# A change to a kernel

A Trainium2 kernel in raw Bass. Each change is traced through the code before it is run; then its result is given, and at the end why.

## The inputs

The reference program's inputs, by name, type and shape:

~~~text
x: float32 [4, 512, 512]
ctx_2048: float32 [4, 512, 512]
L0_ffn_attn_norm_w: float32 [512]
L0_ffn_q_w: float32 [2048, 512]
L0_ffn_k_w: float32 [512, 512]
L0_ffn_v_w: float32 [512, 512]
L0_ffn_o_w: float32 [512, 2048]
L0_ffn_q_norm_w: float32 [128]
L0_ffn_k_norm_w: float32 [128]
L0_ffn_ffn_norm_w: float32 [512]
L0_ffn_gate_w: float32 [8, 512]
L0_ffn_wg: float32 [8, 352, 512]
L0_ffn_wu: float32 [8, 352, 512]
L0_ffn_wd: float32 [8, 512, 352]
~~~

## The kernel

This version passes the check below. Parts that the changes do not touch are left out, as marked.

~~~python
import concourse.bass as bass
from concourse import mybir
from contextlib import ExitStack
F32 = mybir.dt.float32
F32R = mybir.dt.float32r
BF16 = mybir.dt.bfloat16
U32 = mybir.dt.uint32
I32 = mybir.dt.int32
ALU = mybir.AluOpType
ACT = mybir.ActivationFunctionType
AX = mybir.AxisListType
B, S, D = 4, 512, 512
P = 128
NT = B * S // P
TT = S // P
KC = D // P
HD = 128
HQ, HKV = 16, 4
G = HQ // HKV
E, I = 8, 352
# ... lines 21 to 29 left out
ROW = D + 3
RMS, W1, W2 = D, D + 1, D + 2
class Steps:
    def __init__(self, engine, sem, base=0):
        self.engine, self.sem, self.base, self.n = engine, sem, base, 0
    def done(self, ins):
        self.n += 1
        ins.then_inc(self.sem, 1)
    def wait(self):
        self.engine.wait_ge(self.sem, self.base + self.n)
    def chain(self, ins):
        self.done(ins)
        self.wait()
def rsqrt(nc, chain, out, x, t, u):
    chain(nc.vector.tensor_scalar(u.bitcast(U32), x.bitcast(U32), 1, None, ALU.logical_shift_right))
    chain(nc.vector.tensor_scalar(out.bitcast(I32), u.bitcast(I32), -1.0, RSQRT_MAGIC, ALU.mult, ALU.add))
# ... lines 46 to 49 left out
def build(nc, x, ctxT, w_attn, wqkvo, qn, kn, cos, sin, w_ffn, gate, wexp, ident_d, mask_d, dispf_d, disph_d, out):
    with ExitStack() as ctx:
        ident = ctx.enter_context(nc.sbuf_tensor("ident", [P, P], F32))
        logits = ctx.enter_context(nc.sbuf_tensor("logits", [P, NT, E], F32))
        wx_dram = nc.dram_tensor("wx_scratch", (E, 2, P, ECOLS), F32, kind="Internal").ap()
        row_dram = nc.dram_tensor("row_scratch", (B * S, ROW), F32, kind="Internal").ap()
        wcolf, extra = ctx.enter_context(nc.sbuf_tensor("wcolf", [P, KC], F32)), ctx.enter_context(nc.sbuf_tensor("extra", [P, NT, 3], F32))
        last_acc = ctx.enter_context(nc.sbuf_tensor("last_acc", [P, TT, D], F32))
# ... lines 58 to 61 left out
        ecum = ctx.enter_context(nc.sbuf_tensor("ecum", [P, E], I32))
        gu_in, dn_in = ([ctx.enter_context(nc.semaphore(f"{n}{i}")) for i in range(RING_WE)] for n in ("gu_in", "dn_in"))
        def load_expert(sp, e, down):
            for a in range(2):
                at = (e % RING_WE * 2 + a) * ECOLS
                if down:
                    sp.dma_start(we[:, at + KC * GU:at + ECOLS].bitcast(F32), wx_dram[e, a, :, KC * GU:ECOLS]).then_inc(dn_in[e % RING_WE], 16)
                else:
                    sp.dma_start(we[:, at:at + KC * GU].bitcast(F32), wx_dram[e, a, :, 0:KC * GU]).then_inc(gu_in[e % RING_WE], 16)
        idg, ids, eoff, eneed = (ctx.enter_context(nc.sbuf_tensor(n, [P, NTP], I32)) for n in ("idg", "ids", "eoff", "eneed"))
        first, second = (ctx.enter_context(nc.sbuf_tensor(n, [P, NTP], F32)) for n in ("first", "second"))
        xg = [ctx.enter_context(nc.sbuf_tensor(f"xg{i}", [P, ROW], F32)) for i in range(NG)]
        x_in = [ctx.enter_context(nc.semaphore(f"xg_in{i}")) for i in range(NG)]
        moe(nc, dispf_d, disph_d, load_expert, we, gu_in, dn_in, ident, logits, idg, ids, first, second, eoff, eneed, ecum, extra, xg, x_in, last_acc,
# ... lines 76 to 134 left out
ECOLS = KC * GU + IC * D
PIECES = [(k * GU + u * I, I, k) for k in range(KC) for u in range(2)] + [(KC * GU + n * IP, IP, None) for n in range(IC * D // IP)]
NPIECE = E * len(PIECES)
RING_E = 2
NIT = B * HKV
# ... lines 140 to 143 left out
RAW = ([("q", j, c) for j in range(3) for c in range(6)] + [("o", 0, c) for c in range(G)] + [("q", 3, c) for c in range(6)]
# ... lines 145 to 148 left out
def need(engine, sem, count):
    if count > 0:
        engine.wait_ge(sem, count)
def units(it, h, place):
    b, g = divmod(it, HKV)
    slot = (h, place)
    if b + 1 < B:
# ... lines 156 to 158 left out
    for kind, i in FILL.get(slot, ()):
        if (kind != "o" or it) and (it + 1 < NIT or kind in "ou"):
            yield kind, i
    if b + 1 < B:
# ... lines 163 to 173 left out
def mixer(nc, x, ctxT, w_attn, wqkvo, wexp, wx_dram, qn, kn, cos, sin, w_ffn, gate_d, ident_d, mask_d, ident, logits, wcolf, extra, last_acc,
          x2_saved, hid_added, row_dram, out):
    with ExitStack() as ctx:
        def sb(name, shape, dt=F32):
            return ctx.enter_context(nc.sbuf_tensor(name, shape, dt))
        def sem(name):
            return ctx.enter_context(nc.semaphore(name))
# ... lines 181 to 185 left out
        QS = [S - j * P for j in range(TT)]
        PT_AT = [sum(QS[:j]) for j in range(TT)]
        ws_dram = nc.dram_tensor("ws_scratch", (HKV, 2, P, NCH * CH), F32, kind="Internal").ap()
        identb, mask, mask_sb = sb("identb", [P, P], BF16), sb("mask", [P, P], BF16), sb("mask_sb", [P, P])
        tab = {(n, f): sb(f"tab_{n}_{f}", [P, TT, HD]) for n in "qk" for f in "cs"}
        wcol, gate = sb("wcol", [P, KC]), sb("gate", [P, KC, E])
        r2, hms = sb("r2", [P, NT]), sb("hms", [P, NT])
        acc = [last_acc] + [sb(f"acc{i}", [P, TT, D]) for i in range(1, RING_X)]
# ... lines 194 to 197 left out
        hT = [sb(f"hT_{n}", [P, KC, S], F32R) for n in ("hi", "lo")]
        rot = [sb(f"rot{i}", [P, R]) for i in range(2)]
        r = sb("r", [P, TT, R])
        qT = [sb(f"qT_{n}", [P, G, S], F32R) for n in ("hi", "lo")]
        kT = [[sb(f"kT{i}_{n}", [P, S], F32R) for n in ("hi", "lo")] for i in range(2)]
# ... lines 203 to 205 left out
        aT = [sb(f"aT_{n}", [P, RING_A, S], F32R) for n in ("hi", "lo")]
# ... lines 207 to 211 left out
        cb = sb("cb", [P, KC, S])
        camax, camaxall, cinv, cscale = (sb(n, [P, NB]) for n in ("camax", "camaxall", "cinv", "cscale"))
        xw = [sb(f"xw{i}", [P, D]) for i in range(2)]
        xm = sb("xm", [P, D])
# ... lines 216 to 218 left out
        first_rows = [xw[0][:, :], xw[1][:, :], prob[0][:, 0:D], prob[0][:, D:2 * D]]
# ... lines 220 to 230 left out
        bank = [ctx.enter_context(nc.psum_tensor(f"bank{i}", [P, S], F32)) for i in range(8)]
# ... lines 232 to 283 left out
        def _(sp):
            def load_x(f):
# ... lines 286 to 290 left out
                for t in range(TT):
                    sp.dma_start(acc[f % RING_X][:, t, :], x[f * S + t * P:f * S + (t + 1) * P, :]).then_inc(x_in[t], 16)
# ... lines 293 to 297 left out
            def load_raw(n):
                kind, j, c = RAW[n]
# ... lines 300 to 305 left out
                sp.dma_start(stage[n % RING_W], wqkvo[j, c if kind == "q" else QKV + c, :, :]).then_inc(stage_in[n % RING_W], 16)
            def load_exp(m):
# ... lines 308 to 312 left out
                e, (at, cols, _) = m // len(PIECES), PIECES[m % len(PIECES)]
                sp.dma_start(stage[n % RING_W][:, 0:cols], wexp[e, :, at:at + cols]).then_inc(stage_in[n % RING_W], 16)
            def save_exp(m):
                e, (at, cols, _) = m // len(PIECES), PIECES[m % len(PIECES)]
                sp.wait_ge(exp_hi, m + 1)
                sp.dma_start(wx_dram[e, 0, :, at:at + cols], ehi[m % RING_E][:, 0:cols].bitcast(F32)).then_inc(ehi_saved[m % RING_E], 16)
                sp.wait_ge(exp_lo, m + 1)
                sp.dma_start(wx_dram[e, 1, :, at:at + cols], stage[(NRAW + m) % RING_W][:, 0:cols]).then_inc(elo_saved[(NRAW + m) % RING_W], 16)
# ... lines 321 to 345 left out
            def save_x1(f):
                for t in range(TT):
                    sp.wait_ge(x1_ready, TT * f + t + 1)
                    sp.dma_start(out[f * S + t * P:f * S + (t + 1) * P, :], acc[f % RING_X][:, t, :]).then_inc(x1_saved, 16)
            def save_x2(rb):
                sp.wait_ge(o_added, TT * HKV * (rb + 1))
                sp.dma_start(row_dram[rb * S:(rb + 1) * S, 0:D].rearrange("(t p) d -> p t d", p=P), acc[rb % RING_X][:, :, :]).then_inc(x2_saved, 16)
# ... lines 353 to 366 left out
            for it in range(NIT):
# ... lines 368 to 370 left out
                if g == 0 and 1 <= b and b + 1 < B:
# ... lines 372 to 386 left out
                for h in range(G):
                    for place in range(1, 4):
                        for kind, m in units(it, h, place):
                            if kind == "ew":
# ... lines 391 to 393 left out
                        if (h, place) == (0, 3) and g == 2 and b + 1 < B:
                            save_x1(b + 1)
                            if b + 2 < B:
# ... lines 397 to 408 left out
            save_x2(B - 1)
            sp.wait_ge(x1_saved, 16 * TT * B)
# ... lines 411 to 415 left out
        def _(pool):
            def column_maxima(f):
                pool.wait_ge(camax_done, KC * (f + 1))
                nc.gpsimd.partition_all_reduce(camaxall[:, :], camax[:, :], P, bass.bass_isa.ReduceOp.max).then_inc(callmax_done, 1)
            def add_hidden(b):
                pool.wait_ge(x1_saved, 16 * TT * (b + 1))
                pool.wait_ge(o_added, TT * HKV * (b + 1))
                pool.dma_start(out[b * S:(b + 1) * S, :].rearrange("(t p) d -> p t d", p=P), acc[b % RING_X][:, :, :], accum_op=ALU.add).then_inc(hid_added, 16)
# ... lines 424 to 445 left out
            def normalise(it, h, q):
                pool.wait_ge(inverted, 16 * it + 4 * h + q + 1)
                p = prob[(G * it + h) % (LAG + 1)][:, P_AT[q]:P_AT[q] + KEYS[q]]
                nc.gpsimd.tensor_tensor(p, p, rtotal[:, 4 * h + q:4 * h + q + 1].broadcast_to([P, KEYS[q]]), ALU.mult).then_inc(prob_ready, 1)
            def tables():
# ... lines 451 to 460 left out
                for n in "qk":
                    for a in range(2):
                        sl = slice(a * H, (a + 1) * H)
                        other = hrow[n][:, 0:H] if a else wneg[n]
                        nc.gpsimd.tensor_tensor(tab[n, "c"][:, :, sl], c3, hrow[n][:, sl].unsqueeze(1).broadcast_to([P, TT, H]), ALU.mult).then_inc(table_step, 1)
                        nc.gpsimd.tensor_tensor(tab[n, "s"][:, :, sl], s3, other.unsqueeze(1).broadcast_to([P, TT, H]), ALU.mult).then_inc(table_step, 1)
# ... lines 467 to 472 left out
            for it in range(NIT):
# ... lines 474 to 477 left out
                for h in range(G):
                    normalise(it, h, 0)
                    normalise(it, h, 1)
                    for kind, i in units(it, h, 1):
                        if kind in work:
                            work[kind](i)
                    normalise(it, h, 2)
                    for place in (2, 3):
                        for kind, i in units(it, h, place):
                            if kind in work:
                                work[kind](i)
        @block.tensor
        def _(pe):
# ... lines 491 to 539 left out
            def last_transposes(t):
# ... lines 541 to 544 left out
                for k in range(KC):
                    last = nc.tensor.transpose(bank[AUX + t][:, k * P:(k + 1) * P], acc[(B - 1) % RING_X][:, t, k * P:(k + 1) * P], ident[:, :])
                last.then_inc(rt_done, 1)
            def last_route(t):
# ... lines 549 to 551 left out
                for k in range(KC):
                    last = nc.tensor.matmul(bank[PV][:, t * E:(t + 1) * E], r[:, t, k * P:(k + 1) * P], gate[:, k, :], start=(k == 0), stop=(k == KC - 1))
                last.then_inc(rl_done, 1)
            def route(rb, t):
                pe.wait_ge(tok_ready, TT * rb + t + 1)
                pe.wait_ge(gate_ready, 1)
                for k in range(KC):
                    last = nc.tensor.matmul(bank[AUX][:, 0:E], xT[:, k, :], gate[:, k, :], start=(k == 0), stop=(k == KC - 1))
# ... lines 560 to 582 left out
            def transpose_qk(j, i):
# ... lines 584 to 589 left out
                if i == 2 and j:
                    b, g = divmod(it, HKV)
                    if g == 1 and b + 1 < B:
                        pe.wait_ge(x1_ready, TT * (b + 1) + 3)
                    if g == 2 and b + 1 < B:
# ... lines 595 to 599 left out
                at = G * HD if i == 0 else (i - 1) * HD
                for t in range(TT):
                    last = nc.tensor.transpose(bank[TR[i]][:, t * P:(t + 1) * P], r[:, t, at:at + HD], ident[:, :])
# ... lines 603 to 620 left out
            def values(s, j):
# ... lines 622 to 627 left out
                nc.tensor.matmul(bank[PV][:, j * P:S], v[it % (LAG + 1)][:, j, :], pT[:, PT_AT[j]:PT_AT[j] + QS[j]],
# ... lines 629 to 659 left out
            for it in range(NIT):
# ... lines 661 to 665 left out
                def fill(h, place):
                    for kind, i in units(it, h, place):
                        if kind in work:
                            work[kind](i)
# ... lines 670 to 710 left out
        def _(act):
# ... lines 712 to 726 left out
            def dequantise_rows(f, t):
                act.wait_ge(xr_ready, TT * f + t + 1)
                row, back = (xw[t % 2], ascale[t % 2]) if f else (first_rows[t], ascale_all[:, t, :])
                for k in range(KC):
                    sl = slice(k * P, (k + 1) * P)
                    last = nc.scalar.activation(row[:, sl], row[:, sl], ACT.Copy, scale=back[:, k:k + 1])
                last.then_inc(xd_ready, 1)
            def copy_xT(f, t):
# ... lines 735 to 739 left out
                nc.scalar.activation(xT[:, :, :].rearrange("p k n -> p (k n)") if f else r[:, t, 0:D], tr_bank(f, t)[:, :], ACT.Copy).then_inc(xT_ready, 1)
# ... lines 741 to 787 left out
            def square_rows(rb, t):
                act.wait_ge(o_added, TT * (HKV * (rb + 1) - 1) + t + 1)
                act.wait_ge(xt_done, TT * min(rb + 3, B))
# ... lines 791 to 794 left out
            def last_copy(t):
                act.wait_ge(rt_done, NT - TT + t + 1)
                act.wait_ge(qk_tr, (G + 1) * NIT)
                nc.scalar.activation(r[:, t, 0:D], bank[AUX + t][:, :], ACT.Copy).then_inc(tok_ready, 1)
# ... lines 799 to 842 left out
            for dst, src in ((ident[:, :], ident_d), (wcol[:, :], w_attn), (cos_sb, cos), (sin_sb, sin),
                             (hrow["q"], qn.rearrange("(a d) -> a d", a=1).broadcast_to([P, HD])),
                             (hrow["k"], kn.rearrange("(a d) -> a d", a=1).broadcast_to([P, HD]))):
# ... lines 846 to 881 left out
            for it in range(NIT):
# ... lines 883 to 890 left out
                def fill(h, place):
                    for kind, i in units(it, h, place):
                        if kind in work:
                            work[kind](i)
# ... lines 895 to 915 left out
            square_rows(B - 1, 0)
            last_copy(0)
            square_rows(B - 1, 1)
            last_copy(1)
            square_rows(B - 1, 2)
            square_rows(B - 1, 3)
# ... lines 922 to 924 left out
        def _(dve):
            own = Steps(dve, dve_own)
            def rows_stats(f, t):
                dve.wait_ge(x_in[t], 16 * (f + 1))
                own.done(nc.vector.bn_stats(stats[:, t, :], acc[f % RING_X][:, t, :]))
            def rows_norm(f):
                own.wait()
                for t in range(TT):
                    own.done(nc.vector.bn_aggr(mv[:, t, :], stats[:, t, :]))
                own.wait()
# ... lines 935 to 938 left out
            def row_scales(f, t):
# ... lines 940 to 945 left out
                own.done(nc.vector.tensor_scalar(ascale[t % 2][:, :], a, -1.0 / FP8_MAX, None, ALU.mult))
            def first_scales():
# ... lines 948 to 950 left out
                own.done(nc.vector.tensor_scalar(ascale_all[:, :, :], amax_all[:, :, :], -1.0 / FP8_MAX, None, ALU.mult))
            def first_row_maxima(t):
                dve.wait_ge(xhat_ready, t + 1)
                own.done(nc.vector.tensor_reduce(amax_all[:, t, :], first_rows[t].rearrange("p (k d) -> p k d", d=P), AX.X, ALU.max, apply_absolute_value=True))
# ... lines 955 to 958 left out
            def first_spread():
# ... lines 960 to 962 left out
                nc.vector.tensor_copy(cmb[:, :], cmx[:, :].broadcast_to([NB, P])).then_inc(cm_spread, 1)
# ... lines 964 to 996 left out
            def add_product(f, t):
# ... lines 998 to 1002 left out
                own.done(nc.vector.bn_stats(stats2[:, t, :], a))
            def sum_norm(f):
                own.wait()
                for t in range(TT):
                    own.done(nc.vector.bn_aggr(mv2[:, t, :], stats2[:, t, :]))
                own.wait()
# ... lines 1009 to 1015 left out
            def hidden_norm(f):
                rows = slice(f * TT, (f + 1) * TT)
                own.done(nc.vector.tensor_scalar(hms[:, rows], ms[:, :], 0.5e-6, None, ALU.mult))
                rsqrt(nc, own.chain, r2[:, rows], ms[:, :], t1[:, :], t2[:, :])
                dve.sem_inc(r2_ready, 1)
# ... lines 1021 to 1048 left out
            def route_norm(rb):
                dve.wait_ge(squared, TT * (rb + 1))
                rows = slice(rb * TT, (rb + 1) * TT)
                own.chain(nc.vector.tensor_scalar(rms_in[:, :], rms_in[:, :], 1.0 / D, 1e-6, ALU.mult, ALU.add))
                rsqrt(nc, own.chain, rms[:, rows], rms_in[:, :], t1[:, :], t2[:, :])
                dve.sem_inc(rms_ready, 1)
            def keep_logits(rb, t):
                n = TT * rb + t
                dve.wait_ge(rl_done, n + 1)
                nc.vector.tensor_scalar(logits[:, n, :], bank[AUX][:, 0:E], extra[:, n, 0:1], None, ALU.mult).then_inc(lg_ready, 1)
            def rotate(j, t, kv):
                n, at, heads, name = (kv_bank(j, t)[:, 0:HD], G * HD, 1, "k") if kv else (q_bank(j, t)[:, :], 0, G, "q")
# ... lines 1061 to 1073 left out
                o = r[:, t, at:at + heads * HD].rearrange("p (h d) -> p h d", h=heads)
                o2 = rot[t % 2][:, at:at + heads * HD].rearrange("p (h d) -> p h d", h=heads)
                c, s = tab[name, "c"][:, t, :], tab[name, "s"][:, t, :]
                nc.vector.tensor_tensor(o, src, c.unsqueeze(1).broadcast_to([P, heads, HD]), ALU.mult)
                nc.vector.tensor_tensor(o2[:, :, 0:H], src[:, :, H:HD], s[:, 0:H].unsqueeze(1).broadcast_to([P, heads, H]), ALU.mult)
                last = nc.vector.tensor_tensor(o2[:, :, H:HD], src[:, :, 0:H], s[:, H:HD].unsqueeze(1).broadcast_to([P, heads, H]), ALU.mult)
# ... lines 1080 to 1082 left out
            def start_norms(j):
                b = j // HKV
                flat, u = ssum[:, :, :].rearrange("p t h -> p (t h)"), n1[:, :]
                own.chain(nc.vector.scalar_tensor_tensor(ssum[:, :, :], ssum[:, :, :], 0.5 / HD,
                                                         hms[:, b * TT:(b + 1) * TT].unsqueeze(2).broadcast_to([P, TT, G + 1]), ALU.mult, ALU.add))
                own.chain(nc.vector.tensor_scalar(u.bitcast(U32), flat.bitcast(U32), 1, None, ALU.logical_shift_right))
                nc.vector.tensor_scalar(rn[:, :, :].rearrange("p t h -> p (t h)").bitcast(I32), u.bitcast(I32), -1.0,
                                        RSQRT_MAGIC - 2.0 ** 22, ALU.mult, ALU.add).then_inc(norm_seed, 1)
            def first_norms():
# ... lines 1092 to 1097 left out
                dve.sem_inc(norm_done, 1)
            def apply_norms(j):
# ... lines 1100 to 1102 left out
                nc.vector.tensor_tensor(k, k, rn[:, :, G:G + 1].broadcast_to([P, TT, HD]), ALU.mult).then_inc(k_ready, 1)
# ... lines 1104 to 1138 left out
            own.wait()
# ... lines 1140 to 1159 left out
            nc.vector.tensor_tensor(gate[:, :, :], gate[:, :, :], wcolf[:, :].unsqueeze(2).broadcast_to([P, KC, E]), ALU.mult).then_inc(gate_ready, 1)
# ... lines 1161 to 1173 left out
            for it in range(NIT):
# ... lines 1175 to 1179 left out
                        "xr": lambda t: round_rows(b + 1, t), "cm": lambda _: ctx_maxima(b + 1), "cs": lambda _: ctx_scales(b + 1),
                        "cr": lambda k: round_ctx(b + 1, k), "xp": lambda t: add_product(b + 1, t), "yn": lambda _: sum_norm(b + 1),
                        "yr": lambda _: hidden_norm(b + 1), "ht": lambda t: lo_h(b + 1, t),
                        "rn": lambda _: route_norm(b - 1), "rl": lambda t: keep_logits(b - 1, t),
                        "wq": lambda c: lo_qkv(it + 2, c), "wo": lambda c: lo_o(it - 1, c), "ew": lo_exp}
                def fill(h, place):
                    for kind, i in units(it, h, place):
                        if kind in work:
                            work[kind](i)
                for h in range(G):
                    s = G * it + h - LAG
                    maxima(it, h, 0)
                    maxima(it, h, 1)
                    invert(it, h, 0)
                    invert(it, h, 1)
                    maxima(it, h, 2)
                    fill(h, 1)
                    invert(it, h, 2)
                    maxima(it, h, 3)
                    fill(h, 2)
                    invert(it, h, 3)
                    if s >= 0:
                        lo_attn(s)
                    fill(h, 3)
            for s in range(G * NIT - LAG, G * NIT):
                lo_attn(s)
            for t in range(TT):
                add_output(NIT - 1, t)
            route_norm(B - 1)
            dve.wait_ge(rl_done, NT)
            nc.vector.tensor_tensor(logits[:, NT - TT:NT, :], bank[PV][:, 0:TT * E].rearrange("p (t e) -> p t e", e=E),
                                    rms[:, NT - TT:NT].unsqueeze(2).broadcast_to([P, TT, E]), ALU.mult).then_inc(lg_ready, TT)
            dve.wait_ge(lg_ready, NT)
NTILE = B * S * 2 // P + E - 1
NTP = 40
RING_WE = 4
# ... lines 1216 to 1222 stand in the diff
    with ExitStack() as ctx:
        def sb(name, shape, dt=F32):
            return ctx.enter_context(nc.sbuf_tensor(name, shape, dt))
        def sem(name):
            return ctx.enter_context(nc.semaphore(name))
        half, ws = [sb(f"half{i}", [P, 1]) for i in range(2)], [sb(f"ws{i}", [P, 1]) for i in range(2)]
        xT = [[sb(f"xT{i}_{n}", [P, KC, P], F32R) for i in range(2)] for n in ("hi", "lo")]
        sg = [sb(f"sg{i}", [P, I]) for i in range(2)]
        h = [sb(f"hh{i}", [P, IP]) for i in range(2)]
        hT = [[sb(f"hT2_{i}_{n}", [P, IC, P], F32R) for i in range(2)] for n in ("hi", "lo")]
        y = [sb(f"y{i}", [P, D]) for i in range(3)]
        xtr = ctx.enter_context(nc.psum_tensor("xtr", [P, D], F32))
# ... lines 1235 to 1241 stand in the diff
        half_ready, ws_ready = sem("half_ready"), sem("ws_ready")
        pos, tot, rps = gu[0][0][:, 0:E * NT], gu[0][1][:, 0:E], htr[:, 0:2 * NTP]
        JT = 2 * NT
        dispf, disph = sb("dispf", [P, DISPF_COLS]), sb("disph", [P, DISPH_COLS // 2])
        onesb = sb("onesb", [P, P], BF16)
        top, den = sb("rtop", [P, NT]), sb("den", [P, NT])
        best, key = [sb(f"best{c}", [P, NT]) for c in range(2)], sb("key", [P, NT])
        prob, rest, eq = sb("rprob", [P, NT, E]), sb("rest", [P, NT, E]), sb("eq", [P, NT, E])
        c1, c2 = sb("c1", [P, NT, E]), sb("c2", [P, NT, E])
        chT, incl, excl = sb("chT", [P, E * NT], BF16), sb("incl", [P, E * NT], BF16), sb("excl", [P, E * NT], BF16)
        nt, cum, base, one8 = sb("nt", [P, E]), sb("cum", [P, E]), sb("tbase", [P, E]), sb("one8", [P, E])
        slot = sb("slot", [P, E * NT])
        sl, hi = sb("sl", [P, JT]), sb("hi", [P, JT])
        hib, lob = sb("hib", [P, JT], BF16), sb("lob", [P, JT], BF16)
        spare = we[:, (RING_WE - 1) * 2 * ECOLS:RING_WE * 2 * ECOLS].bitcast(BF16)
        oh, iotas = (spare[:, i * P * JT:(i + 1) * P * JT].rearrange("p (q n) -> p q n", n=JT) for i in range(2))
        same = spare[:, 2 * P * JT:2 * P * JT + NTP * JT].rearrange("p (i n) -> p i n", n=JT)
        rhs = spare[:, 3 * P * JT:3 * P * JT + 2 * NTP * JT].rearrange("p (v i n) -> p v i n", i=NTP, n=JT)
        zrow = sb("zrow", [P, D])
# ... lines 1261 to 1274 stand in the diff
        def _(sp):
            def landed(e, down):
                sp.wait_ge((dn_in if down else gu_in)[e % RING_WE], 32 * (e // RING_WE + 1))
                sp.sem_inc(dn_ready if down else gu_ready, 1)
# ... lines 1279 to 1288 stand in the diff
            landed(0, True)
            for i in range(NG):
                sp.wait_ge(x_in[i], 16)
            for e in range(1, RING_WE):
                load_expert(sp, e, False)
                load_expert(sp, e, True)
            for e in range(1, RING_WE):
                landed(e, False)
                landed(e, True)
            for e in range(RING_WE, E):
                tiles = sp.value_load(ecum[0:1, e - RING_WE:e - RING_WE + 1], min_val=1, max_val=NTILE + 1)
                sp.wait_ge(up_done, tiles)
                load_expert(sp, e, False)
                landed(e, False)
                sp.wait_ge(down_done, tiles)
                load_expert(sp, e, True)
                landed(e, True)
        @block.gpsimd
        def _(pool):
            def gather(i):
                pool.wait_ge(xtr_done, i - NG + 1)
                pool.wait_ge(h_ready, i - NG + 1)
                pool.wait_ge(ws_ready, i - NG + 1)
                pool.indirect_dma_start(xg[i % NG][:, :], None, row_dram, bass.IndirectOffsetOnAxis(ap=idg[:, i:i + 1], axis=0)).then_inc(x_in[i % NG], 16)
            nc.gpsimd.memset(zrow[:, :], 0.0).then_inc(zeroed, 1)
            nc.gpsimd.memset(onesb[:, :], 1.0).then_inc(consts, 1)
            nc.gpsimd.memset(one8[:, :], 1.0).then_inc(consts, 1)
            pool.wait_ge(consts, 2)
            pool.wait_ge(extra_saved, 16)
            pool.wait_ge(x2_saved, 16 * B)
            pool.dma_start(out[(B - 1) * S:B * S, :].rearrange("(t p) d -> p t d", p=P), last_acc[:, :, :], accum_op=ALU.add).then_inc(hid_added, 16)
            pool.wait_ge(sources, 1)
# ... lines 1321 to 1335 stand in the diff
                pe.wait_ge(x_in[i % NG], 16 * (i // NG + 1))
                if i:
                    pe.wait_ge(xT_ready, i)
                for k in range(KC):
                    last = nc.tensor.transpose(xtr[:, k * P:(k + 1) * P], xg[i % NG][:, k * P:(k + 1) * P], ident[:, :])
                last.then_inc(xtr_done, 1)
            def up(i, at):
                pe.wait_ge(xT_ready, i + 1)
                if i >= 2:
                    pe.wait_ge(h_ready, i - 1)
                for u in range(2):
                    for k in range(KC):
                        for n, (a, c) in enumerate(SPLITS):
                            last = nc.tensor.matmul(gu[i % 2][u][:, 0:I], xT[a][i % 2][:, k, :], we[:, bass.ds(at + (c * ECOLS + k * GU + u * I), I)],
                                                    start=(k == 0 and n == 0), stop=(k == KC - 1 and n == 2))
                last.then_inc(up_done, 1)
            def transposes_h(i):
                pe.wait_ge(h_ready, i + 1)
                if i:
                    pe.wait_ge(hT_ready, i)
                for c in range(IC):
                    last = nc.tensor.transpose(htr[:, c * P:(c + 1) * P], h[i % 2][:, c * P:(c + 1) * P], ident[:, :])
                last.then_inc(htr_done, 1)
            def down(i, at):
                pe.wait_ge(hT_ready, i + 1)
                if i >= 2:
                    pe.wait_ge(y_ready, i - 1)
                for c in range(IC):
                    for n, (a, b) in enumerate(SPLITS):
                        last = nc.tensor.matmul(dn[i % 2][:, :], hT[a][i % 2][:, c, :], we[:, bass.ds(at + (b * ECOLS + KC * GU + c * D), D)],
                                                start=(c == 0 and n == 0), stop=(c == IC - 1 and n == 2))
                last.then_inc(down_done, 1)
            def offset(i):
                return pe.value_load(eoff[0:1, i:i + 1], min_val=0, max_val=(RING_WE - 1) * 2 * ECOLS)
            def expert(i):
                return pe.value_load(eneed[0:1, i:i + 1], min_val=1, max_val=E)
            pe.wait_ge(consts, 2)
            pe.wait_ge(h_in, 16)
            pe.wait_ge(counted, 1)
            nc.tensor.matmul(tot, onesb[:, :], incl[:, :].rearrange("p (e t) -> p e t", t=NT)[:, :, NT - 1], start=True, stop=True)
            nc.tensor.matmul(pos, trib, chT[:, :], start=True, stop=False)
            nc.tensor.matmul(pos, onesb[:, :], excl[:, :], start=False, stop=True).then_inc(placed, 1)
            for n in range(JT):
                pe.wait_ge(onehots, 1 if n < NT else 2)
                last = nc.tensor.matmul(rps, oh[:, :, n], rhs[:, :, :, n], start=(n == 0), stop=(n == JT - 1))
            last.then_inc(inverted, 1)
            transposes(0)
            now, before = offset(0), None
            for i in range(NTILE):
                ahead = offset(i + 1) if i + 1 < NTILE else None
                pe.wait_ge(gu_ready, expert(i))
                up(i, now)
                if i + 1 < NTILE:
                    transposes(i + 1)
                if i:
                    pe.wait_ge(dn_ready, expert(i - 1))
                    down(i - 1, before)
                transposes_h(i)
                before, now = now, ahead
            pe.wait_ge(dn_ready, expert(NTILE - 1))
            down(NTILE - 1, before)
        @block.scalar
        def _(act):
# ... lines 1399 to 1405 stand in the diff
                act.wait_ge(xtr_done, i + 1)
                if i >= 2:
                    act.wait_ge(up_done, i)
                nc.scalar.activation(xT[0][i % 2][:, :, :], xtr[:, :].rearrange("p (k n) -> p k n", n=P), ACT.Copy).then_inc(xT_hi, 1)
            def hi_hidden(i):
                act.wait_ge(htr_done, i + 1)
                if i >= 2:
                    act.wait_ge(down_done, i)
                nc.scalar.activation(hT[0][i % 2][:, :, :], htr[:, 0:IP].rearrange("p (c n) -> p c n", n=P), ACT.Copy).then_inc(hT_hi, 1)
            act.wait_ge(shifted, 1)
            nc.scalar.activation(prob[:, :, :], prob[:, :, :], ACT.Exp).then_inc(exped, 1)
            act.wait_ge(h_in, 16)
            nc.scalar.activation(iotas[:, :, :], iotab.unsqueeze(2).broadcast_to([P, P, JT]), ACT.Copy).then_inc(spread, 1)
            act.wait_ge(weighed, 2)
            act.dma_start(row_dram[:, RMS:ROW].rearrange("(t p) d -> p t d", p=P), extra[:, :, :]).then_inc(extra_saved, 16)
            hi_x(0)
            for i in range(NTILE):
                act.wait_ge(up_done, i + 2)
                act.wait_ge(x_in[i % NG], 16 * (i // NG + 1))
                if i >= 2:
                    act.wait_ge(h_ready, i - 1)
                nc.scalar.activation(sg[i % 2][:, :], gu[i % 2][0][:, 0:I], ACT.Silu, scale=xg[i % NG][:, RMS:RMS + 1]).then_inc(silu_done, 1)
                if i + 1 < NTILE:
                    hi_x(i + 1)
                if i:
                    scale_y(i - 1)
                hi_hidden(i)
            scale_y(NTILE - 1)
        @block.vector
        def _(dve):
            own = Steps(dve, own_sem)
            row = [P, NT, E]
            V = nc.vector
            def wide(t):
                return t[:, :].unsqueeze(2).broadcast_to(row)
            def choose(values, c, chosen):
# ... lines 1442 to 1452 left out
            def slot_weight(i):
# ... lines 1454 to 1457 left out
                if i >= 2:
                    dve.wait_ge(y_ready, i - 1)
# ... lines 1460 to 1477 left out
            own.chain(V.tensor_scalar(den[:, :], den[:, :], 1e-9, None, ALU.add))
            own.chain(V.reciprocal(top[:, :], den[:, :]))
            for c in range(2):
                V.tensor_tensor(extra[:, :, 1 + c], best[c][:, :], top[:, :], ALU.mult).then_inc(weighed, 1)
            dve.wait_ge(placed, 1)
            dve.wait_ge(consts, 2)
            own.chain(V.tensor_scalar(nt[:, :], tot, 63.5, 1.0 / P, ALU.add, ALU.mult))
            own.chain(V.tensor_scalar(nt[:, :], nt[:, :], ROUND23, None, ALU.add))
            own.chain(V.tensor_scalar(nt[:, :], nt[:, :], ROUND23, None, ALU.subtract))
            own.chain(V.tensor_tensor_scan(cum[:, :], one8[:, :], nt[:, :], 0.0, ALU.mult, ALU.add))
            own.chain(V.tensor_tensor(base[:, :], cum[:, :], nt[:, :], ALU.subtract))
            own.chain(V.tensor_scalar(base[:, :], base[:, :], float(P), None, ALU.mult))
            own.chain(V.tensor_tensor(slot[:, :].rearrange("p (e t) -> p e t", t=NT), pos.rearrange("p (e t) -> p e t", t=NT),
                                      base[:, :].unsqueeze(2).broadcast_to([P, E, NT]), ALU.add))
            slots = slot[:, :].rearrange("p (e t) -> p t e", t=NT)
            own.done(V.tensor_tensor(c1[:, :, :], c1[:, :, :], slots, ALU.mult))
            own.chain(V.tensor_tensor(c2[:, :, :], c2[:, :, :], slots, ALU.mult))
            own.done(V.tensor_reduce(sl[:, 0:NT], c1[:, :, :], AX.X, ALU.add))
            own.chain(V.tensor_reduce(sl[:, NT:JT], c2[:, :, :], AX.X, ALU.add))
            own.chain(V.tensor_scalar(hi[:, :], sl[:, :], 63.5, 1.0 / P, ALU.subtract, ALU.mult))
            own.chain(V.tensor_scalar(hi[:, :], hi[:, :], ROUND23, None, ALU.add))
            own.chain(V.tensor_scalar(hi[:, :], hi[:, :], ROUND23, None, ALU.subtract))
            own.done(V.tensor_copy(hib[:, :], hi[:, :]))
            own.chain(V.scalar_tensor_tensor(lob[:, :], hi[:, :], -float(P), sl[:, :], ALU.mult, ALU.add))
            grid = [P, NTP, JT]
            dve.wait_ge(h_in, 16)
            own.chain(V.tensor_tensor(same[:, :, :], i40b.rearrange("p (i n) -> p i n", n=JT), hib[:, :].unsqueeze(1).broadcast_to(grid), ALU.is_equal))
            own.done(V.tensor_tensor(rhs[:, 0, :, :], same[:, :, :], code.unsqueeze(1).broadcast_to(grid), ALU.mult))
            own.chain(V.tensor_scalar(rhs[:, 1, :, :], same[:, :, :], pidx, None, ALU.mult))
            dve.wait_ge(spread, 1)
            for c in range(2):
                some = slice(c * NT, (c + 1) * NT)
                V.tensor_tensor(oh[:, :, some], iotas[:, :, some], lob[:, some].unsqueeze(1).broadcast_to([P, P, NT]), ALU.is_equal).then_inc(onehots, 1)
            own.chain(V.tensor_tensor(ge[:, :, :], tile_no.unsqueeze(2).broadcast_to([P, NTP, E]),
                                      cum[:, :].unsqueeze(1).broadcast_to([P, NTP, E]), ALU.is_ge))
# ... lines 1513 to 1518 stand in the diff
            own.done(V.tensor_scalar(ecum[:, :], cum[:, :], 1.0, None, ALU.add))
            dve.wait_ge(inverted, 1)
            own.chain(V.tensor_copy(res[:, :, :], rps.rearrange("p (v i) -> p v i", i=NTP)))
            own.done(V.tensor_scalar(second[:, :], res[:, 0, :], NT + 0.5, None, ALU.is_gt))
            own.done(V.tensor_scalar(first[:, :], res[:, 0, :], NT + 0.5, None, ALU.is_lt))
            own.chain(V.tensor_scalar(tmp[:, :], res[:, 0, :], 0.5, None, ALU.is_lt))
            own.chain(V.scalar_tensor_tensor(res[:, 0, :], second[:, :], -float(NT), res[:, 0, :], ALU.mult, ALU.add))
# ... lines 1526 to 1532 stand in the diff
                dve.wait_ge(silu_done, i + 1)
                if i >= 2:
                    dve.wait_ge(htr_done, i - 1)
                nc.vector.scalar_tensor_tensor(h[i % 2][:, 0:I], gu[i % 2][1][:, 0:I], xg[i % NG][:, RMS:RMS + 1], sg[i % 2][:, :],
                                               ALU.mult, ALU.mult).then_inc(h_ready, 1)
                if i + 1 < NTILE:
                    lo_x(i + 1)
                dve.wait_ge(hT_hi, i + 1)
                if i >= 2:
                    dve.wait_ge(down_done, i)
                nc.vector.tensor_tensor(hT[1][i % 2][:, :, :], htr[:, 0:IP].rearrange("p (c n) -> p c n", n=P), hT[0][i % 2][:, :, :].bitcast(F32),
                                        ALU.subtract).then_inc(hT_ready, 1)
                slot_weight(i)
def kernel(x, ctx_2048, L0_ffn_attn_norm_w, L0_ffn_q_w, L0_ffn_k_w, L0_ffn_v_w, L0_ffn_o_w, L0_ffn_q_norm_w, L0_ffn_k_norm_w,
           L0_ffn_ffn_norm_w, L0_ffn_gate_w, L0_ffn_wg, L0_ffn_wu, L0_ffn_wd):
    import numpy as np
    import concourse.bacc as bacc
    from concourse.bass_utils import run_bass_kernel_spmd
    f = np.float32
    qT = np.asarray(L0_ffn_q_w).reshape(HKV, G * HD, D).transpose(0, 2, 1)
    kT = np.asarray(L0_ffn_k_w).reshape(HKV, HD, D).transpose(0, 2, 1)
    vT = np.asarray(L0_ffn_v_w).reshape(HKV, HD, D).transpose(0, 2, 1)
    oT = np.asarray(L0_ffn_o_w).T.reshape(HKV, G, HD, D)
    wqkvo = np.zeros((HKV, 10, P, 512), f)
    wqkvo[:, 0:4] = qT.reshape(HKV, KC, P, 512)
    kv = np.concatenate([kT, vT], axis=2).reshape(HKV, 2, 2, P, 2 * HD)
    wqkvo[:, 4:6] = kv.transpose(0, 1, 3, 2, 4).reshape(HKV, 2, P, 512)
    wqkvo[:, 6:10] = oT
    wexp = np.zeros((E, P, ECOLS), f)
    gu = np.concatenate([np.asarray(L0_ffn_wg), np.asarray(L0_ffn_wu)], axis=1).transpose(0, 2, 1).reshape(E, KC, P, GU)
    wexp[:, :, :KC * GU] = gu.transpose(0, 2, 1, 3).reshape(E, P, KC * GU)
    padded = np.zeros((E, IP, D), f)
    padded[:, :I] = np.asarray(L0_ffn_wd).transpose(0, 2, 1)
    wexp[:, :, KC * GU:] = padded.reshape(E, IC, P, D).transpose(0, 2, 1, 3).reshape(E, P, IC * D)
    gate = np.asarray(L0_ffn_gate_w).T.reshape(KC, P, E).transpose(1, 0, 2)
    p, jt = np.arange(P, dtype=f), np.arange(2 * NT)
    reset = np.ones((E, NT), f)
# ... lines 1570 to 1577 stand in the diff
    disph = np.ascontiguousarray((disph.view(np.uint32) >> 16).astype(np.uint16)).view(f)
    freqs = (f(1.0) / np.power(f(1000000.0), np.arange(0, HD, 2, dtype=f) / f(HD), dtype=f)).astype(f)
    angle = np.outer(np.arange(S, dtype=f), freqs).astype(f)
    tables = [t.astype(f).reshape(TT, P, HD // 2).transpose(1, 0, 2).reshape(P, TT * HD // 2) for t in (np.cos(angle), np.sin(angle))]
    mask = np.where(np.arange(P)[None, :] > np.arange(P)[:, None], f(-1e30), f(0.0)).astype(f)
    arrays = {
        "x": np.asarray(x).reshape(B * S, D), "ctxT": np.asarray(ctx_2048).transpose(0, 2, 1), "w_attn": np.asarray(L0_ffn_attn_norm_w).reshape(KC, P).T,
        "wqkvo": wqkvo, "qn": np.asarray(L0_ffn_q_norm_w), "kn": np.asarray(L0_ffn_k_norm_w), "cos": tables[0], "sin": tables[1],
        "w_ffn": np.asarray(L0_ffn_ffn_norm_w).reshape(KC, P).T, "gate": gate, "wexp": wexp, "ident": np.eye(P, dtype=f), "mask": mask, "dispf": dispf, "disph": disph,
    }
# ... lines 1588 to 1594 stand in the diff
~~~

## The check

Each version is built for the chip and then run in the instruction-level simulator with its race detector on. The run must end, and the outputs must be finite and agree with the reference within bounds. A version can fail by a data race, a semaphore race, a deadlock, NaN or inf, wrong values, a read of memory that it has not written, or a refusal by the build. The simulator fills memory that was never written with NaN and refuses most reads of bytes that still belong to an earlier tile.

## Change 1, to the kernel above

~~~diff
--- before.py
+++ after.py
@@ -1216,7 +1216,7 @@
 ROUND23 = 1.5 * 2.0 ** 23
 NG = 4
 EARLY = 2
-DISPF_COLS = 2 * E * NT + 2 + NTP
+DISPF_COLS = 2 * E * NT + 1 + 4 * NTP
 DISPH_COLS = 2 * P + 2 * NT + NTP * 2 * NT
 def moe(nc, dispf_d, disph_d, load_expert, we, gu_in, dn_in, ident, logits, idg, ids, first, second, eoff, eneed, ecum, extra, xg, x_in, last_acc,
         x2_saved, hid_added, row_dram, out):
@@ -1235,7 +1235,7 @@
         gu = [[ctx.enter_context(nc.psum_tensor(f"gu{i}_{u}", [P, D], F32)) for u in range(2)] for i in range(2)]
         htr = ctx.enter_context(nc.psum_tensor("htr", [P, D], F32))
         dn = [ctx.enter_context(nc.psum_tensor(f"dn{i}", [P, D], F32)) for i in range(2)]
-        y_out = sem("y_out")
+        y_out = [sem(f"y_out{i}") for i in range(3)]
         gu_ready, dn_ready, xT_hi, hT_hi = sem("gu_ready"), sem("dn_ready"), sem("exT_hi"), sem("ehT_hi")
         xtr_done, xT_ready, up_done, silu_done, h_ready = (sem(n) for n in ("xtr_done", "xT_ready", "eup_done", "esilu_done", "h_ready"))
         htr_done, hT_ready, down_done, y_ready, padded = (sem(n) for n in ("htr_done", "hT_ready", "edown_done", "y_ready", "padded"))
@@ -1261,14 +1261,16 @@
         res = sb("res", [P, 2, NTP])
         tmp, wrap = sb("tmp40", [P, NTP]), sb("wrap40", [P, NTP])
         ge = sb("ge", [P, NTP, E])
+        starts, owedf, owed = sb("starts", [P, NTP]), sb("owedf", [P, 2, NTP]), sb("owed", [P, 2, NTP], I32)
         zeroed, pad_saved, extra_saved = sem("zeroed"), sem("pad_saved"), sem("extra_saved")
         f_in, h_in, own_sem, shifted, exped = sem("dispf_in"), sem("disph_in"), sem("down_own"), sem("shifted"), sem("exped")
-        spread, sources = sem("spread"), sem("sources")
+        spread, sources, owed_ready, out_free = sem("spread"), sem("sources"), sem("owed_ready"), sem("out_free")
         consts, counted, placed, weighed, onehots, inverted = (sem(n) for n in ("dconsts", "counted", "placed", "weighed", "onehots", "dinverted"))
         block = ctx.enter_context(nc.Block())
         at = 2 * E * NT
         reset_f, order = dispf[:, 0:E * NT], dispf[:, E * NT:at].rearrange("p (t e) -> p t e", e=E)
-        pidx, pad_row, tile_no = dispf[:, at:at + 1], dispf[:, at + 1:at + 2], dispf[:, at + 2:at + 2 + NTP]
+        pidx, pad_rows, tile_no = dispf[:, at:at + 1], dispf[:, at + 1:at + 1 + NTP], dispf[:, at + 1 + NTP:at + 1 + 2 * NTP]
+        landed_by = dispf[:, at + 1 + 2 * NTP:at + 1 + 4 * NTP].rearrange("p (d i) -> p d i", i=NTP)
         table = disph[:, :].bitcast(BF16)
         trib, iotab, code, i40b = table[:, 0:P], table[:, P:2 * P], table[:, 2 * P:2 * P + JT], table[:, 2 * P + JT:2 * P + JT + NTP * JT]
         @block.sync
@@ -1279,10 +1281,11 @@
             sp.dma_start(dispf[:, :], dispf_d).then_inc(f_in, 16)
             sp.dma_start(disph[:, :], disph_d).then_inc(h_in, 16)
             sp.wait_ge(zeroed, 1)
-            sp.dma_start(out[B * S:B * S + P, :], zrow[:, :]).then_inc(pad_saved, 16)
+            for n in range(3):
+                sp.dma_start(out[B * S + n * P:B * S + (n + 1) * P, :], zrow[:, :]).then_inc(pad_saved, 16)
             load_expert(sp, 0, False)
             load_expert(sp, 0, True)
-            sp.wait_ge(pad_saved, 16)
+            sp.wait_ge(pad_saved, 16 * 3)
             sp.sem_inc(up_done, 1)
             sp.sem_inc(down_done, 1)
             landed(0, False)
@@ -1321,15 +1324,22 @@
             for i in range(NG):
                 pool.indirect_dma_start(xg[i][:, :], None, row_dram, bass.IndirectOffsetOnAxis(ap=idg[:, i:i + 1], axis=0)).then_inc(x_in[i], 16)
             pool.wait_ge(hid_added, 16 * B)
+            def other_rows(i):
+                back = range(1, min(i, 2) + 1)
+                counts = [pool.value_load(owed[0:1, d - 1, i:i + 1], min_val=16, max_val=16 * NTILE) for d in back]
+                pool.wait_ge(y_ready, i + 1)
+                for d, count in zip(back, counts):
+                    pool.wait_ge(y_out[(i - d) % 3], count)
+                pool.sem_inc(out_free, 1)
+            pool.wait_ge(owed_ready, 1)
             for i in range(NTILE):
-                pool.wait_ge(y_ready, i + 1)
+                other_rows(i)
+                pool.indirect_dma_start(out, bass.IndirectOffsetOnAxis(ap=ids[:, i:i + 1], axis=0), y[i % 3][:, :], None,
+                                        compute_op=ALU.add).then_inc(y_out[i % 3], 16)
                 if i + NG < NTILE:
                     gather(i + NG)
-                if i:
-                    pool.wait_ge(y_out, 16 * i)
-                pool.indirect_dma_start(out, bass.IndirectOffsetOnAxis(ap=ids[:, i:i + 1], axis=0), y[i % 3][:, :], None,
-                                        compute_op=ALU.add).then_inc(y_out, 16)
-            pool.wait_ge(y_out, 16 * NTILE)
+            for k in range(3):
+                pool.wait_ge(y_out[k], 16 * len(range(k, NTILE, 3)))
         @block.tensor
         def _(pe):
             def transposes(i):
@@ -1399,7 +1409,7 @@
             def scale_y(i):
                 act.wait_ge(down_done, i + 2)
                 if i >= 3:
-                    act.wait_ge(y_out, 16 * (i - 2))
+                    act.wait_ge(y_out[i % 3], 16 * (i // 3))
                 act.wait_ge(ws_ready, i + 1)
                 nc.scalar.activation(y[i % 3][:, :], dn[i % 2][:, :], ACT.Copy, scale=ws[i % 2][:, :]).then_inc(y_ready, 1)
             def hi_x(i):
@@ -1513,6 +1523,10 @@
             own.chain(V.tensor_reduce(tmp[:, :], ge[:, :, :], AX.X, ALU.add))
             own.done(V.tensor_scalar(eneed[:, :], tmp[:, :], float(E - 1), 1.0, ALU.min, ALU.add))
             own.chain(V.tensor_scalar(tmp[:, :], tmp[:, :], float(E - 1), None, ALU.min))
+            own.chain(V.tensor_tensor(starts[:, 1:NTP], tmp[:, 1:NTP], tmp[:, 0:NTP - 1], ALU.not_equal))
+            own.chain(V.scalar_tensor_tensor(owedf[:, :, 1:NTP], starts[:, 1:NTP].unsqueeze(1).broadcast_to([P, 2, NTP - 1]), 16.0, landed_by[:, :, 1:NTP],
+                                             ALU.mult, ALU.add))
+            V.tensor_scalar(owed[:, :, 1:NTP], owedf[:, :, 1:NTP], 16.0, None, ALU.max).then_inc(owed_ready, 1)
             own.chain(V.tensor_scalar(wrap[:, :], tmp[:, :], RING_WE - 0.5, -float(RING_WE), ALU.is_gt, ALU.mult))
             own.chain(V.tensor_tensor(tmp[:, :], tmp[:, :], wrap[:, :], ALU.add))
             own.chain(V.tensor_scalar(eoff[:, :], tmp[:, :], float(2 * ECOLS), None, ALU.mult))
@@ -1526,7 +1540,8 @@
             own.chain(V.tensor_scalar(res[:, 0, :], res[:, 0, :], -1.0, 0.0, ALU.add, ALU.max))
             own.chain(V.scalar_tensor_tensor(res[:, 1, :], res[:, 0, :], float(P), res[:, 1, :], ALU.mult, ALU.add))
             V.tensor_copy(idg[:, :], res[:, 1, :]).then_inc(sources, 1)
-            own.chain(V.scalar_tensor_tensor(ids[:, :], tmp[:, :], pad_row, res[:, 1, :], ALU.mult, ALU.add))
+            own.chain(V.tensor_tensor(tmp[:, :], tmp[:, :], pad_rows, ALU.mult))
+            own.chain(V.tensor_tensor(ids[:, :], tmp[:, :], res[:, 1, :], ALU.add))
             dve.wait_ge(sources, 1)
             lo_x(0)
             for i in range(NTILE):
@@ -1570,8 +1585,8 @@
     reset[:, 0] = 0
     every = np.ones((P, 1), f)
     dispf = np.concatenate([
-        every * reset.reshape(1, -1), every * np.tile(E - np.arange(E, dtype=f), NT)[None, :], p[:, None], B * S + p[:, None],
-        every * np.arange(NTP, dtype=f)[None, :]], axis=1).astype(f)
+        every * reset.reshape(1, -1), every * np.tile(E - np.arange(E, dtype=f), NT)[None, :], p[:, None], B * S + P * (np.arange(NTP, dtype=f) % 3)[None, :] + p[:, None],
+        every * np.arange(NTP, dtype=f)[None, :], every * np.concatenate([16 * ((np.arange(NTP) - d) // 3) for d in (1, 2)])[None, :]], axis=1).astype(f)
     disph = np.concatenate([
         (p[:, None] < p[None, :]).astype(f), every * p[None, :], every * (jt % NT + 1 + NT * (jt // NT)).astype(f)[None, :],
         every * np.repeat(np.arange(NTP, dtype=f), 2 * NT)[None, :]], axis=1).astype(f)
@@ -1588,7 +1603,7 @@
     arrays = {f"in_{n}": np.ascontiguousarray(a) for n, a in arrays.items()}
     nc = bacc.Bacc("TRN2", target_bir_lowering=False, num_devices=1)
     args = [nc.dram_tensor(n, a.shape, mybir.dt.from_np(a.dtype), kind="ExternalInput").ap() for n, a in arrays.items()]
-    out = nc.dram_tensor("out", (B * S + P, D), F32, kind="ExternalOutput").ap()
+    out = nc.dram_tensor("out", (B * S + 3 * P, D), F32, kind="ExternalOutput").ap()
     build(nc, *args, out)
     r = run_bass_kernel_spmd(nc, [arrays], core_ids=[0])
     return r.results[0]["out"][:B * S].reshape(B, S, D)
~~~

### Trace

1. The diff, hunk by hunk.
- `DISPF_COLS` becomes `2 * E * NT + 1 + 4 * NTP`.
- `y_out` becomes three semaphores.
- `starts`, `owedf`, `owed` (int32), `owed_ready`, `out_free` are new. `pad_row` becomes `pad_rows`, `tile_no` moves, and `landed_by` is a new view.
- SP zeroes three pad blocks and waits for 48.
- Pool gets `other_rows(i)`; the scatter moves ahead of `gather(i + NG)`; the final wait covers three semaphores.
- `scale_y` waits on `y_out[i % 3]`.
- DVE adds three instructions for `owed` and splits the `ids` computation in two.
- Host tables and `out` grow.

2. Table layout. E=8, NT=16, NTP=40, so `at` = 256 and the width is 256 + 1 + 160 = 417. The host concatenates 128 + 128 + 1 + 40 (pads) + 40 (tile numbers) + 80 (landed) = 417. `pidx` is column 256, `pad_rows` 257 to 296, `tile_no` 297 to 336, `landed_by` 337 to 416 with d outermost, matching `for d in (1, 2)`. The pad expression broadcasts [1,40] with [128,1] to [128,40]. Layout agrees.

3. Space. `dispf` grows by 119 columns, 476 B; `starts` 160 B, `owedf` 320 B, `owed` 320 B: about 1.3 KB per partition. The visible large items are the weight ring of 4·2·4352·4 = 139264 B, `last_acc` 8192, `xg` 8240, `xT` 8192, `hT` 6144, `y` 6144, `sg` and `h` 5888, `zrow` 2048, and the two tables about 4800. With the small routing tiles the sum is near 198 KB, against about 208 KiB usable. The allocation line of `we` is left out, but this estimate leaves more than 10 KB.

4. Pad rows. Are all written before an accumulate reads them? SP stores rows 2048+128n for n = 0..2 from `zrow` after `zeroed`, so 2048 to 2431 are covered, and `out` has 2048 + 384 = 2432 rows. All three stores count on `pad_saved`, and only the full 48 passes. SP then raises `down_done`; `scale_y(i)` waits for `down_done` at `i + 2`, which needs that increment, and the scatter waits for `y_ready`. The zeros therefore land first.

5. `ids`. For a pad slot `tmp` is 1 and both `res` planes give 0, so `ids` = 2048 + 128·(i % 3) + p; for a real slot `tmp` is 0 and `ids` is the token. `tmp` is multiplied in place and chained before the add, and the maximum, 2431, is in bounds and exact in fp32. Pool only waits on `sources` for `idg`; who orders `ids`? The chain's own wait precedes the DVE tile loop, which raises `h_ready`; `up`, `down` and `scale_y` follow through hidden tile 0, and `y_ready` reaches Pool. Ordered.

6. `owed` writers and readers. `tmp` at that point holds min(expert, 7), chained. `starts[:, 1:40]` compares neighbours, `owedf[:, :, 1:40]` = 16·starts + landed, and `owed` = max(that, 16). Column 0 is never written in any of them. Pool reads column i only with `back = range(1, min(i, 2) + 1)`: nothing for i=0, d=1 for i=1, both afterwards to i=38. No unwritten column is read. At i=1, d=2 the table holds -16, but max lifts it and it is not loaded. `owed_ready` increments on the producing instruction and Pool waits for it before any load.

7. Bounds and legality. The largest count is i=38: d=1 gives 16·(37//3) + 16 = 208, d=2 gives 16·12 + 16 = 208; the declared range is 16 to 624. All DVE operands start at partition 0 in SBUF, so the different-quadrant hazard in the Trainium skill's VectorE page does not arise. Register counts in `wait_ge` follow the same form as SP's `up_done, tiles`. At most two loaded counts are needed at once.

8. Do the waits name the right scatter? Tile i-d is number (i-d)//3 + 1 on its semaphore, so 16·((i-d)//3) means its predecessor landed and one more 16 means itself landed. i=1: `y_out[0]` at 16, tile 0 landed. i=2: both at 16. i=10 with a new expert: d=1, tile 9, `y_out[0]` at 48+16 = 64, exactly tiles 0,3,6,9; d=2, tile 8, `y_out[2]` at 32+16 = 48, tiles 2,5,8. i=10 without a new expert: 48 and 32, already met.

9. Overlapping rows. The Trainium skill's DMA page warns that an accumulate loses another write landing between its read and write, so which scatters can be in flight together? Within one expert a token occurs once, provided the two choices differ, so its tiles name disjoint rows; pad blocks differ for i, i-1, i-2. If the expert starts at i, steps 8's counts hold i-1 and i-2, and tile i-3 is held by `scale_y(i)` through `y_out[i % 3]`. If it started at i-1, Pool already waited there for i-2 and i-3 before going on. Older tiles landed through the same slot chain. Trailing all-pad tiles keep expert 7 and use only pad blocks.

10. Could one wait be met by mixed increments? Tile i+3 on the same semaphore is issued only after `scale_y(i+3)` saw 16·((i+3)//3), that is, tile i's full sixteen. One scatter per semaphore is in flight, which is what the DMA page demands. The final waits are 16·13 for each of the three slots, 39 tiles. `out_free` is only incremented.

11. `y` reuse: tile 3 waits for 16 on `y_out[0]`, tile 38 for 192 on `y_out[2]`, twelve earlier scatters (2 to 35). Correct for `y[i % 3]`.

12. Deadlock. `y_ready` for tile i needs `down(i)`, in PE's trip i+1 behind `transposes(i+2)`. Before trip i, Pool has issued gathers to i+3, so x for i+2 is present. At i=37 and 38 no gather is due. The new `y_out` waits name only earlier scatters. No cycle appears; `gather` merely follows the scatter instead of preceding it.

13. Weighing. The riskiest access is the scatter into `out` while one or two earlier ones are in flight. Disjoint rows within an expert, three pad blocks and the `owed` counts at expert changes close it on real addresses. A residual risk is a race check that takes each indirect write as all of `out`; the printed lines do not show that. The forecast is a pass.

Verdict before the run: it passes the check (chance of passing: 75 in 100).

### Result

The version passed the check. It also gave the right result on a Trainium2 chip.

## Why change 1 passed

A near version failed with a semaphore race:

~~~text
SemaphoreRace: Pool (I-15708) waits for semaphore $216 y_out0 >= 1, which can be met part-way through Pool (I-15690) (incremented it to 16): on hardware the wait may pass before all of it has landed.
~~~

From that version to this one (the hunks that bear on the fault; 5 others are left out):

~~~diff
--- before.py
+++ after.py
@@ -1262,5 +1262,5 @@
         tmp, wrap = sb("tmp40", [P, NTP]), sb("wrap40", [P, NTP])
         ge = sb("ge", [P, NTP, E])
-        starts, owed = sb("starts", [P, 2, NTP]), sb("owed", [P, 2, NTP], I32)
+        starts, owedf, owed = sb("starts", [P, NTP]), sb("owedf", [P, 2, NTP]), sb("owed", [P, 2, NTP], I32)
         zeroed, pad_saved, extra_saved = sem("zeroed"), sem("pad_saved"), sem("extra_saved")
         f_in, h_in, own_sem, shifted, exped = sem("dispf_in"), sem("disph_in"), sem("down_own"), sem("shifted"), sem("exped")
@@ -1326,5 +1327,5 @@
             def other_rows(i):
                 back = range(1, min(i, 2) + 1)
-                counts = [pool.value_load(owed[0:1, d - 1, i:i + 1], min_val=1, max_val=16 * NTILE) for d in back]
+                counts = [pool.value_load(owed[0:1, d - 1, i:i + 1], min_val=16, max_val=16 * NTILE) for d in back]
                 pool.wait_ge(y_ready, i + 1)
                 for d, count in zip(back, counts):
@@ -1523,9 +1524,8 @@
             own.done(V.tensor_scalar(eneed[:, :], tmp[:, :], float(E - 1), 1.0, ALU.min, ALU.add))
             own.chain(V.tensor_scalar(tmp[:, :], tmp[:, :], float(E - 1), None, ALU.min))
-            for d in range(2):
-                own.done(V.tensor_tensor(starts[:, d, 1:NTP], tmp[:, 1:NTP], tmp[:, 0:NTP - 1], ALU.not_equal))
-            own.wait()
-            own.chain(V.tensor_tensor(starts[:, :, 1:NTP], starts[:, :, 1:NTP], landed_by[:, :, 1:NTP], ALU.mult))
-            V.tensor_scalar(owed[:, :, 1:NTP], starts[:, :, 1:NTP], 1.0, None, ALU.max).then_inc(owed_ready, 1)
+            own.chain(V.tensor_tensor(starts[:, 1:NTP], tmp[:, 1:NTP], tmp[:, 0:NTP - 1], ALU.not_equal))
+            own.chain(V.scalar_tensor_tensor(owedf[:, :, 1:NTP], starts[:, 1:NTP].unsqueeze(1).broadcast_to([P, 2, NTP - 1]), 16.0, landed_by[:, :, 1:NTP],
+                                             ALU.mult, ALU.add))
+            V.tensor_scalar(owed[:, :, 1:NTP], owedf[:, :, 1:NTP], 16.0, None, ALU.max).then_inc(owed_ready, 1)
             own.chain(V.tensor_scalar(wrap[:, :], tmp[:, :], RING_WE - 0.5, -float(RING_WE), ALU.is_gt, ALU.mult))
             own.chain(V.tensor_tensor(tmp[:, :], tmp[:, :], wrap[:, :], ALU.add))
@@ -1585,6 +1586,6 @@
     every = np.ones((P, 1), f)
     dispf = np.concatenate([
-        every * reset.reshape(1, -1), every * np.tile(E - np.arange(E, dtype=f), NT)[None, :], p[:, None], B * S + p[:, None],
-        every * np.arange(NTP, dtype=f)[None, :], every * np.concatenate([16 * ((np.arange(NTP) - d) // 3 + 1) for d in (1, 2)])[None, :]], axis=1).astype(f)
+        every * reset.reshape(1, -1), every * np.tile(E - np.arange(E, dtype=f), NT)[None, :], p[:, None], B * S + P * (np.arange(NTP, dtype=f) % 3)[None, :] + p[:, None],
+        every * np.arange(NTP, dtype=f)[None, :], every * np.concatenate([16 * ((np.arange(NTP) - d) // 3) for d in (1, 2)])[None, :]], axis=1).astype(f)
     disph = np.concatenate([
         (p[:, None] < p[None, :]).astype(f), every * p[None, :], every * (jt % NT + 1 + NT * (jt // NT)).astype(f)[None, :],
~~~

The weakest place is the wait in `other_rows` on the previous two tiles' scatters, whose threshold is a number computed by DVE. The line that keeps it right is the `scalar_tensor_tensor` that forms `owedf` as `starts` times 16.0 plus `landed_by`, followed by `max` with 16.0. With `landed_by` = 16·((i−d)//3), every loaded count is a whole number of scatters. Without a new expert it names completions that the slot chain already requires, or 16 for the first ones; with a new expert it adds the tile's own sixteen.

The near version multiplied `starts` by 16·((i−d)//3 + 1) and clamped with `max` at 1.0, with `min_val=1`. Where no expert began, the count was 1. That is the message's `y_out0 >= 1`, met part-way through the scatter that raised it to 16: likely tile 0's scatter against the wait of trip 1 or 2.

The deciding rule comes from the message, and the DMA page of the Trainium skill agrees: only the full sixteen means that the data has landed. One scatter in flight per semaphore, held by `act.wait_ge(y_out[i % 3], 16 * (i // 3))`, keeps a later scatter from filling the count.

The trace in hindsight. The forecast was right. Steps 8 and 10 decided it: whole multiples of 16, and one scatter in flight per semaphore. The recounts agree: 39 tiles, 417 table columns, 208 at i=38 for both distances, 64 and 48 at i=10 with a new expert, 192 for tile 38's slot, and row 2431 as the highest.

Step 3 rested on the unprinted allocation of `we`, and step 9 on two differing choices per token, whose selection lines are partly left out. The build settles the space doubt of step 3. The pass also settles step 13's doubt: the race check did not object to the indirect writes in flight together. The reported chip run gave the right result; the near version's behaviour on a chip is not run.

To carry over. When a DMA wait takes its threshold from a computed table, check that every entry, including the clamped "nothing owed" ones, is a whole multiple of 16, and that every increment of that semaphore which the wait does not count is ordered after the wait or after the increments that it counts.
